# Output-projection weight preparation moved into the last attention quad, and the final residual add moved from GpSimd to VectorE

A Trainium2 kernel in raw Bass, reviewed for correctness before it was run.

## The reference

~~~python
import numpy as np
import jax
import jax.numpy as jnp
def _softmax(x, axis=-1):
    return jax.nn.softmax(x, axis=axis)
def _gelu(x):
    return jax.nn.gelu(x, approximate=True)
def _silu(x):
    return jax.nn.silu(x)
def _sigmoid(x):
    return jax.nn.sigmoid(x)
def _layernorm(x, axis=-1, eps=1e-05):
    m = jnp.mean(x, axis=axis, keepdims=True)
    v = jnp.var(x, axis=axis, keepdims=True)
    return (x - m) / jnp.sqrt(v + eps)
def _scatter_add(tgt, idx, src, axis=0):
    return tgt.at[idx].add(src)
def _segment_sum(src, seg, n):
    return jax.ops.segment_sum(src, seg, n)
kernel_name = 'mk_recurrent_d1_jaxref_r8_23be85'
def setup_inputs(seed: int=0):
    np.random.seed(seed)
    _w = jnp.asarray
    def _L0_attn_setup():
        import jax, jax.numpy as jnp
        import numpy as np
        import math
        D_MODEL = 512
        N_HEADS = 32
        HEAD_DIM = D_MODEL // N_HEADS
        CLIP_QKV = 8.0
        ALIBI_BIAS_MAX = 8
        LN_EPS = 1e-05
        def _alibi_slopes(total_num_heads: int, alibi_bias_max: int) -> jnp.ndarray:
            next_p2 = 2 ** math.ceil(math.log2(total_num_heads))
            m = jnp.arange(1, next_p2 + 1, dtype=jnp.float32) * (alibi_bias_max / next_p2)
            slopes = 1.0 / jnp.power(2.0, m)
            if next_p2 != total_num_heads:
                slopes = jnp.concatenate([slopes[1::2], slopes[::2]])[:total_num_heads]
            return slopes
        def _layer_norm(x, w, b):
            mu = jnp.mean(x, axis=-1, keepdims=True)
            var = jnp.var(x, axis=-1, keepdims=True)
            return (x - mu) * jax.lax.rsqrt(var + LN_EPS) * w + b
        key = jax.random.key(seed)
        k0, k1, k2 = jax.random.split(key, 3)
        B, S = (2, 256)
        return {'hidden_states': jax.random.normal(k0, (B, S, D_MODEL), dtype=jnp.float32), 'w_qkv': jax.random.normal(k1, (3 * D_MODEL, D_MODEL), dtype=jnp.float32) * 0.02, 'q_ln_w': jnp.ones((D_MODEL,), jnp.float32), 'q_ln_b': jnp.zeros((D_MODEL,), jnp.float32), 'k_ln_w': jnp.ones((D_MODEL,), jnp.float32), 'k_ln_b': jnp.zeros((D_MODEL,), jnp.float32), 'w_out': jax.random.normal(k2, (D_MODEL, D_MODEL), dtype=jnp.float32) * 0.02}
    _L0_attn_in = _L0_attn_setup()
    def _L0_ffn_setup():
        import jax, jax.numpy as jnp
        import numpy as np
        B_, S, D_IN, D_OUT = (4, 256, 512, 512)
        N, RANK, ALPHA = (8, 16, 32)
        SCALE = ALPHA / RANK
        key = jax.random.key(seed)
        kx, ka, kb, kw, kbias = jax.random.split(key, 5)
        x = jax.random.normal(kx, (B_, S, D_IN), dtype=jnp.float32)
        lora_A = jax.random.normal(ka, (N, RANK, D_IN), dtype=jnp.float32) * (1.0 / np.sqrt(D_IN))
        lora_B = jax.random.normal(kb, (N, D_OUT, RANK), dtype=jnp.float32) * (1.0 / np.sqrt(RANK))
        W = jax.random.normal(kw, (D_OUT, D_IN), dtype=jnp.float32) * (1.0 / np.sqrt(D_IN))
        bias = jax.random.normal(kbias, (D_OUT,), dtype=jnp.float32) * 0.01
        lora_weights = jnp.full((N,), 1.0 / N, dtype=jnp.float32)
        return {'x': x, 'lora_A': lora_A, 'lora_B': lora_B, 'W': W, 'bias': bias, 'lora_weights': lora_weights}
    _L0_ffn_in = _L0_ffn_setup()
    _d = {'L0_attn_hidden_states': _L0_attn_in['hidden_states'], 'L0_attn_w_qkv': _L0_attn_in['w_qkv'], 'L0_attn_q_ln_w': _L0_attn_in['q_ln_w'], 'L0_attn_q_ln_b': _L0_attn_in['q_ln_b'], 'L0_attn_k_ln_w': _L0_attn_in['k_ln_w'], 'L0_attn_k_ln_b': _L0_attn_in['k_ln_b'], 'L0_attn_w_out': _L0_attn_in['w_out'], 'L0_ffn_lora_A': _L0_ffn_in['lora_A'], 'L0_ffn_lora_B': _L0_ffn_in['lora_B'], 'L0_ffn_W': _L0_ffn_in['W'], 'L0_ffn_bias': _L0_ffn_in['bias'], 'L0_ffn_lora_weights': _L0_ffn_in['lora_weights']}
    _x0 = _d['L0_attn_hidden_states']
    _d['L0_attn_hidden_states'] = jax.random.normal(jax.random.fold_in(jax.random.key(seed), 1), (2, 1024, 512), dtype=_x0.dtype)
    del _x0
    return _d
def reference(L0_attn_hidden_states, L0_attn_w_qkv, L0_attn_q_ln_w, L0_attn_q_ln_b, L0_attn_k_ln_w, L0_attn_k_ln_b, L0_attn_w_out, L0_ffn_lora_A, L0_ffn_lora_B, L0_ffn_W, L0_ffn_bias, L0_ffn_lora_weights):
    def _L0_attn_ref(hidden_states, w_qkv, q_ln_w, q_ln_b, k_ln_w, k_ln_b, w_out):
        import jax, jax.numpy as jnp
        import numpy as np
        import math
        D_MODEL = 512
        N_HEADS = 32
        HEAD_DIM = D_MODEL // N_HEADS
        CLIP_QKV = 8.0
        ALIBI_BIAS_MAX = 8
        LN_EPS = 1e-05
        def _alibi_slopes(total_num_heads: int, alibi_bias_max: int) -> jnp.ndarray:
            next_p2 = 2 ** math.ceil(math.log2(total_num_heads))
            m = jnp.arange(1, next_p2 + 1, dtype=jnp.float32) * (alibi_bias_max / next_p2)
            slopes = 1.0 / jnp.power(2.0, m)
            if next_p2 != total_num_heads:
                slopes = jnp.concatenate([slopes[1::2], slopes[::2]])[:total_num_heads]
            return slopes
        def _layer_norm(x, w, b):
            mu = jnp.mean(x, axis=-1, keepdims=True)
            var = jnp.var(x, axis=-1, keepdims=True)
            return (x - mu) * jax.lax.rsqrt(var + LN_EPS) * w + b
        B, S, D = hidden_states.shape
        qkv = jnp.einsum('bsd,ed->bse', hidden_states, w_qkv)
        qkv = jnp.clip(qkv, -CLIP_QKV, CLIP_QKV)
        q, k, v = jnp.split(qkv, 3, axis=-1)
        q = _layer_norm(q, q_ln_w, q_ln_b)
        k = _layer_norm(k, k_ln_w, k_ln_b)
        q = q.reshape(B, S, N_HEADS, HEAD_DIM)
        k = k.reshape(B, S, N_HEADS, HEAD_DIM)
        v = v.reshape(B, S, N_HEADS, HEAD_DIM)
        scale = HEAD_DIM ** (-0.5)
        scores = jnp.einsum('bqhd,bkhd->bhqk', q, k) * scale
        pos = jnp.arange(S)
        rel = pos[None, :] - pos[:, None]
        slopes = _alibi_slopes(N_HEADS, ALIBI_BIAS_MAX)
        bias = slopes[:, None, None] * rel.astype(jnp.float32)
        causal = rel <= 0
        scores = jnp.where(causal[None, None], scores + bias[None], -jnp.inf)
        probs = jax.nn.softmax(scores, axis=-1)
        attn = jnp.einsum('bhqk,bkhd->bqhd', probs, v).reshape(B, S, D)
        return jnp.einsum('bsd,ed->bse', attn, w_out)
    def _L0_ffn_ref(x, lora_A, lora_B, W, bias, lora_weights):
        import jax, jax.numpy as jnp
        import numpy as np
        B_, S, D_IN, D_OUT = (4, 256, 512, 512)
        N, RANK, ALPHA = (8, 16, 32)
        SCALE = ALPHA / RANK
        h = jnp.einsum('bsd,nrd->nbsr', x, lora_A)
        coef = (SCALE * lora_weights)[:, None, None]
        lora_out = jnp.einsum('nbsr,nor->bso', h, lora_B * coef)
        base = jnp.einsum('bsd,od->bso', x, W) + bias
        return base + lora_out
    x = L0_attn_hidden_states
    xn = _layernorm(x, axis=-1)
    s = _L0_attn_ref(xn, L0_attn_w_qkv, L0_attn_q_ln_w, L0_attn_q_ln_b, L0_attn_k_ln_w, L0_attn_k_ln_b, L0_attn_w_out)
    g = _silu(_L0_ffn_ref(xn, L0_ffn_lora_A, L0_ffn_lora_B, L0_ffn_W, L0_ffn_bias, L0_ffn_lora_weights))
    x = x + s * g
    return x
_drawn_inputs = setup_inputs
def setup_inputs(seed=0):
    import zlib
    import numpy as np
    out = dict(_drawn_inputs(seed))
    spreads = {'L0_attn_q_ln_w': (1.0, 0.6),
     'L0_attn_q_ln_b': (0.0, 0.8),
     'L0_attn_k_ln_w': (1.0, 0.6),
     'L0_attn_k_ln_b': (0.0, 2.0),
     'L0_ffn_lora_weights': (0.125, 0.6)}
    factors = {'L0_ffn_bias': 64.0}
    for name, (base, spread) in spreads.items():
        noise = np.random.default_rng([zlib.crc32(name.encode()), seed]).standard_normal(out[name].shape)
        drawn = base * np.exp(spread * noise) if base else spread * noise
        out[name] = jnp.asarray(drawn.astype(out[name].dtype))
    for name, factor in factors.items():
        out[name] = (out[name] * factor).astype(out[name].dtype)
    return out
~~~

## The kernel before

This version passed the check below.

Parts that the change does not touch are left out, as marked.

~~~python
from contextlib import ExitStack
import concourse.bass as bass
from concourse import mybir
F32 = mybir.dt.float32
F32R = mybir.dt.float32r
BF16 = mybir.dt.bfloat16
ALU = mybir.AluOpType
ACT = mybir.ActivationFunctionType
AX = mybir.AxisListType
P = 128
B, S, D = 2, 1024, 512
H = 32
HD = D // H
DC = D // P
TILES = B * S // P
GT = 4
GROUPS = TILES // GT
SB = S // P
CLIP = 8.0
LN_EPS = 1e-5
NR, LR = 8, 16
LORA_SCALE = 32 / LR
QH = 4
QUADS = B * H // QH
BUFS = 3
PARTS = 3
N_ALIBI = 4 * PARTS
TERMS = [(0, 0), (0, 1), (0, 2), (1, 0), (1, 1), (2, 0)]
R_DOT = N_ALIBI
R_MAX = R_DOT + len(TERMS) * HD
K_MAX = R_MAX
K_EXP = R_MAX + PARTS
CW = 512
MASKED = -1e30
UNITS = [(c, kb) for c in range(2) for kb in range(4 * (c + 1))]
NU = len(UNITS)
# ... lines 37 to 49 left out
PIECES = max_pieces()
NP = len(PIECES)
# ... lines 52 to 69 left out
PV_COLS = 4.3
EARLY = 1.02
SLOTS = piece_schedule()
# ... lines 73 to 77 left out
def build(nc, x_in, w_qkv, q_w, q_b, k_w, k_b, w_out, lora_a, lora_b, ffn_w, ffn_bias, lora_w, alibi, out):
    with ExitStack() as ctx:
        sem = lambda name: ctx.enter_context(nc.semaphore(name))
        sb = lambda name, shape, dt: ctx.enter_context(nc.sbuf_tensor(name, shape, dt))
        scratch = {(t, part): nc.dram_tensor(f"{t}{part + 1}_scratch", [B, D, S], BF16, kind="Internal").ap()
                   for t in "qk" for part in range(PARTS)}
        bank = [ctx.enter_context(nc.psum_tensor(f"bank{i}", [P, 512], F32)) for i in range(4)]
        score_t = ctx.enter_context(nc.psum_tensor("score_t", [P, 4, 512], F32))
        v_all = sb("v_all", [P, QUADS, SB, QH * HD], F32)
        z_all = sb("z_all", [P, TILES, D], F32)
        ident = sb("ident", [P, P], F32)
        ident_b = sb("ident_b", [P, P], BF16)
        mask_b = sb("mask_b", [P, P], BF16)
        project_stage(nc, sem, bank, score_t, scratch, v_all, z_all, ident, ident_b, mask_b,
                      x_in, w_qkv, q_w, q_b, k_w, k_b, lora_a, lora_b, ffn_w, ffn_bias, lora_w)
        attn = v_all
        attend_stage(nc, sem, bank, score_t, scratch, alibi, v_all, ident, ident_b, mask_b, attn)
        combine_stage(nc, sem, bank, x_in, w_out, z_all, attn, ident, out)
def project_stage(nc, sem, bank, score_t, scratch, v_all, z_all, ident, ident_b, mask_b,
                  x_in, w_qkv, q_w, q_b, k_w, k_b, lora_a, lora_b, ffn_w, ffn_bias, lora_w):
    WG = 4
    with ExitStack() as ctx:
        sb = lambda name, shape, dt: ctx.enter_context(nc.sbuf_tensor(name, shape, dt))
        wt_hi = sb("wt_hi", [P, DC, WG * D], F32R)
        wt_lo = sb("wt_lo", [P, DC, WG * D], F32R)
        w_raw = [sb(f"w_raw{i}", [P, 4, D], F32) for i in range(2)]
        xt = sb("xt", [P, GT, D], F32)
# ... lines 105 to 163 left out
        UP = 4
        SMALL = 16 * (1 + DC + 2 + 4 * DC)
# ... lines 166 to 177 left out
        with nc.Block() as block:
# ... lines 179 to 217 left out
            def _(pool):
# ... lines 219 to 230 left out
                def unit(n, par, k, pair_par):
                    pool.wait_ge(qk_p1, n + 1)
                    pool.tensor_tensor(rest[par][:, :, :], full[par][:, :, :], part[0][par][:, :, :], ALU.subtract).then_inc(qk_rest, 1)
                    pool.wait_ge(qk_p2, n + 1)
                    pool.tensor_tensor(part[2][par][:, :, :], rest[par][:, :, :], part[1][par][:, :, :], ALU.subtract).then_inc(qk_p3, 1)
                def body(g, first, last):
                    for t in range(GT):
# ... lines 238 to 242 left out
            def _(act):
                act.sem_inc(qk_full, FULL0)
                for n in range(WG * DC):
                    g, dc = n // DC, n % DC
                    act.wait_ge(w_turned, n + 1)
                    act.activation(wt_hi[:, dc, g * D:(g + 1) * D], qk_bank[n % 2][:, :], ACT.Copy).then_inc(w_hi_done, 1)
                def x_deviation(n):
                    act.wait_ge(x_stat, n + 1)
                    act.activation(sd[:, 2:3], mv[:, 2, 1:2], ACT.Sqrt, bias=eps[:, 0:1]).then_inc(x_sd, 1)
                def x_split(n, par):
                    act.wait_ge(x_turned, n + 1)
                    act.activation(xT_hi[par][:, :, :], turn_bank[par][:, :].rearrange("p (c t) -> p c t", c=DC),
                                   ACT.Copy).then_inc(x_hi, 1)
                act.wait_ge(consts, 7)
                x_deviation(0)
# ... lines 258 to 260 left out
                def unit(n, par, k, pair_par):
# ... lines 262 to 269 left out
                    act.wait_ge(qk_full, 2 * n + 2 + FULL0)
                    act.activation(part[0][par][:, :, :], full[par][:, :, :], ACT.Copy).then_inc(qk_p1, 1)
                def body(g, first, last):
                    for t in range(GT):
# ... lines 274 to 286 left out
            def _(pe):
                pe.wait_ge(consts, 7)
                def turn_weights(n):
# ... lines 290 to 299 left out
                    else:
                        pe.wait_ge(lbt_ready, 1)
                        pe.matmul(dst[:, :], la[:, dc * P:(dc + 1) * P], lbt[:, :], start=True, stop=False)
                        for t in range(4):
                            mm = pe.matmul(dst[:, t * P:(t + 1) * P], w_raw[g % 2][:, t, dc * P:(dc + 1) * P], ident[:, :],
                                           start=False, stop=(t == 3))
                    mm.then_inc(w_turned, 1)
                def turn_x(n, t):
                    pe.wait_ge(x_norm, n + 1)
                    for c in range(DC):
                        mm = pe.transpose(turn_bank[t % 2][:, c * P:(c + 1) * P], xt[:, t, c * P:(c + 1) * P], ident[:, :])
                    mm.then_inc(x_turned, 1)
                def project(n, t, which, signal):
                    wcols = slice(which * D, (which + 1) * D)
                    terms = [(xT_hi, wt_hi), (xT_hi, wt_lo), (xT_lo, wt_hi)]
                    for j, (a, w) in enumerate(terms):
                        for c in range(DC):
                            mm = pe.matmul(out_bank[which], a[t % 2][:, c, :], w[:, c, wcols],
                                           start=(j == 0 and c == 0), stop=(j == 2 and c == DC - 1))
                    mm.then_inc(signal, 1)
                pe.wait_ge(lb_scaled, 1)
                for t in range(DC):
                    mm = pe.transpose(turn_bank[1][:, t * P:(t + 1) * P], lb[:, t, :], ident[:, :])
                mm.then_inc(lb_turned, 1)
                for n in range(WG * DC):
                    turn_weights(n)
# ... lines 326 to 329 left out
                def unit(n, par, k, pair_par):
                    pe.wait_ge(qk_norm, (n >> 2) * 2 + 2)
                    pe.wait_ge(qk_full, 2 * n - 2 + FULL0)
                    for x in range(2):
                        c = 2 * (k % 2) + x
                        for t in range(2):
                            mm = pe.transpose(qk_bank[par][:, (2 * x + t) * P:(2 * x + t + 1) * P],
                                              qk[pair_par][:, k // 2, t, c * P:(c + 1) * P], ident[:, :])
                    mm.then_inc(qk_turned, 1)
                def body(g, first, last):
                    for t in range(GT):
# ... lines 341 to 363 left out
            def _(v):
# ... lines 365 to 377 left out
                for n in range(WG * DC):
                    g, dc = n // DC, n % DC
                    v.wait_ge(w_hi_done, n + 1)
                    v.tensor_tensor(wt_lo[:, dc, g * D:(g + 1) * D], qk_bank[n % 2][:, :],
                                    wt_hi[:, dc, g * D:(g + 1) * D].bitcast(F32), ALU.subtract).then_inc(w_lo_done, 1)
                CHAIN = 5
                chained = [0]
# ... lines 385 to 388 left out
                def stats(slot, src, base):
                    chain(v.bn_stats(st[:, slot, :], src), base)
                    v.sem_inc(waited, 1)
                    return v.bn_aggr(mv[:, slot, :], st[:, slot, :])
                def x_stats(t, k, base):
                    v.wait_ge(x_in_sem[t], 16 * k)
                    stats(2, xt[:, t, :], base).then_inc(x_stat, 1)
                def x_normalise(n, t, base):
                    v.wait_ge(x_sd, n + 1)
                    chain(v.reciprocal(rs[:, 2:3], sd[:, 2:3]), base)
                    v.tensor_scalar(xt[:, t, :], xt[:, t, :], mv[:, 2, 0:1], rs[:, 2:3], ALU.subtract, ALU.mult).then_inc(x_norm, 1)
                def x_split(n, par):
                    v.wait_ge(x_hi, n + 1)
                    v.tensor_tensor(xT_lo[par][:, :, :], turn_bank[par][:, :].rearrange("p (c t) -> p c t", c=DC),
                                    xT_hi[par][:, :, :].bitcast(F32), ALU.subtract).then_inc(x_lo, 1)
                x_stats(0, 1, 0)
                x_normalise(0, 0, 0)
# ... lines 406 to 410 left out
                def body(g, first, last):
                    for t in range(GT):
# ... lines 413 to 421 left out
                        for i, ready in ((0, q_out), (1, k_out)):
                            v.wait_ge(ready, n + 1)
                            v.tensor_scalar(pair[:, i, t % 2, :], out_bank[i], -CLIP, CLIP, ALU.max, ALU.min).then_inc(qk_clip, 1)
                            v.wait_ge(qk_clip, 2 * n + i + 3)
                            agg = stats(i, pair[:, i, t % 2, :], base)
# ... lines 427 to 434 left out
                        dst = vt[:, bass.ds(half, 1), :, bass.ds((g % 2) * GT + t, 1), :].rearrange("p a m k f -> p (a m k) f")
                        v.tensor_scalar(dst, out_bank[2].rearrange("p (m f) -> p m f", f=QH * HD), -CLIP, CLIP,
                                        ALU.max, ALU.min).then_inc(v_done, 1)
                        if nxt:
# ... lines 439 to 441 left out
                        for i in range(2):
                            ins = v.tensor_scalar(pair[:, i, t % 2, :], pair[:, i, t % 2, :], mv[:, i, 0:1], rs[:, i:i + 1],
                                                  ALU.subtract, ALU.mult)
                        ins.then_inc(qk_norm, 1)
                        v.wait_ge(z_out, n + 1)
                        v.tensor_tensor(z_all[:, bass.ds(n, 1), :].rearrange("p a d -> p (a d)"), out_bank[3], bias_bc[:, :],
                                        ALU.add).then_inc(z_done, 1)
                groups(v, body)
                for k in range(UP):
                    part2((2 * GROUPS - 1) * UP + k, k % 2, k, 1)
def attend_stage(nc, sem, bank, score_t, scratch, alibi, v_all, ident, ident_b, mask_b, attn):
    with ExitStack() as ctx:
        sb = lambda name, shape, dt: ctx.enter_context(nc.sbuf_tensor(name, shape, dt))
        qT = [sb(f"qT{i}", [P, QH, S], BF16) for i in range(BUFS)]
        kT = [sb(f"kT{i}", [P, QH, S], BF16) for i in range(BUFS)]
        vq = [sb(f"vq{i}", [P, SB, QH, 32], F32) for i in range(BUFS)]
        prob = [sb(f"prob{i}", [P, QH, CW], F32) for i in range(3)]
        oT = [sb(f"oT{i}", [P, CW], F32) for i in range(2)]
        top = sb("top", [P, 2, SB, QH], F32)
        mrest = sb("mrest", [P, 4, QH], F32)
        msplit = [sb(f"msplit{i}", [P, 4, QH, PARTS], BF16) for i in range(2)]
        mrow = [sb(f"mrow{i}", [QH * PARTS, CW], BF16) for i in range(2)]
        inv = sb("inv", [P, 4, QH], F32)
        ones = sb("ones", [PARTS, QH, S], BF16)
        alibi_b = alibi.bitcast(BF16)
        score_q = [bank[0], bank[1]]
        out_t = bank[2]
        turn = bank[3]
        turn_b = turn[:, :].bitcast(BF16)
        loaded = [sem(f"qk_loaded{i}") for i in range(BUFS)]
        ones_set = sem("ones_set")
        ones_in = sem("ones_in")
        quad_free = sem("quad_free")
        v_copied = sem("v_copied")
        piece_out = sem("piece_out")
        piece_max = sem("piece_max")
        top_done = sem("top_done")
        m_split = [sem(f"m_split{c}") for c in range(2)]
        m_chain = sem("m_chain")
        v_filled = sem("v_filled")
        turned = sem("turned")
        turn_free = sem("turn_free")
        m_rows = [sem(f"m_rows{c}") for c in range(2)]
        m_in = [sem(f"m_in{c}") for c in range(2)]
        st_out = sem("st_out")
        exp_done = sem("exp_done")
        pv_done = sem("pv_done")
        o_taken = sem("o_taken")
        inv_done = sem("inv_done")
        o_norm = sem("o_norm")
        HU = 2 * NU
        LOADS = 16 * 2 * (len(TERMS) + 1)
        EXP0, PIECE0, PV0, FREE0, ROWS0, TURN0 = 2, 2, 3, 2, 64, 1
        def quads(eng, step):
            with eng.Fori(0, QUADS // BUFS - 1) as i:
                for s in range(BUFS):
                    step(i * BUFS + s, s, i, BUFS)
            for n in range(QUADS - QUADS % BUFS - BUFS, QUADS):
                step(n, n % BUFS, n // BUFS, QUADS - 1 - n)
        with nc.Block() as block:
            @block.sync
            def _(sp):
                def load(n, s):
                    for tile, t in ((kT[s], 1), (qT[s], 0)):
                        sp.dma_start(tile[0:N_ALIBI, :, :], alibi_b[t].rearrange("(m h) r s -> m r h s", h=QH)[bass.ds(n % (H // QH), 1)]
                                     .rearrange("a r h s -> (a r) h s")).then_inc(loaded[s], 16)
                        for k, term in enumerate(TERMS):
                            src = scratch["qk"[t], term[t]].rearrange("b (m h d) s -> (b m) d h s", h=QH, d=HD)
                            r0 = R_DOT + HD * k
                            sp.dma_start(tile[r0:r0 + HD, :, :], src[bass.ds(n, 1)].rearrange("a d h s -> (a d) h s"))\
                              .then_inc(loaded[s], 16)
                def send_rows(s, c):
                    for h in range(QH):
                        sp.dma_start(qT[s][R_MAX:K_EXP, h, c * CW:(c + 1) * CW], mrow[c][PARTS * h:PARTS * (h + 1), :])\
                          .then_inc(m_in[c], 16)
                load(0, 0)
                sp.wait_ge(ones_set, 1)
                for s in range(BUFS):
                    sp.dma_start(kT[s][R_MAX:K_EXP, :, :], ones[:, :, :]).then_inc(ones_in, 16)
                load(1, 1)
                sp.wait_ge(m_rows[0], 1)
                send_rows(0, 0)
                def step(n, s, i, left):
                    sp.wait_ge(m_rows[1], n + 1)
                    send_rows(s, 1)
                    if left >= 2:
                        sp.wait_ge(quad_free, n + FREE0)
                        load(n + 2, (s + 2) % BUFS)
                    if left >= 1:
                        sp.wait_ge(m_rows[0], n + 2)
                        send_rows((s + 1) % BUFS, 0)
                quads(sp, step)
                sp.wait_ge(m_in[0], 64 * QUADS)
                sp.wait_ge(m_in[1], 64 * QUADS + ROWS0)
            @block.gpsimd
            def _(pool):
                pool.sem_inc(m_in[1], ROWS0)
                pool.memset(ones[:, :, :], 1.0).then_inc(ones_set, 1)
                for i in range(BUFS):
# ... lines 541 to 545 left out
                copy_v(0, 0)
                def step(n, s, i, left):
                    if left:
                        pool.wait_ge(quad_free, n - 1 + FREE0)
# ... lines 550 to 552 left out
            def _(act):
                act.sem_inc(exp_done, EXP0)
                def maxima_rows(c, wait_rows, use):
                    act.wait_ge(turned, use)
                    if wait_rows is not None:
                        act.wait_ge(m_in[c], wait_rows)
                    act.activation(mrow[c][:, :], turn_b[0:QH * PARTS, 0:CW], ACT.Copy).then_inc(m_rows[c], 1)
                maxima_rows(0, None, 1)
                def take_output(n, c):
                    last_unit = 4 * (c + 1) - 1 if c == 0 else NU - 1
                    act.wait_ge(pv_done, n * NU + last_unit + 1 + PV0)
                    act.activation(oT[c][:, :], out_t[:, :], ACT.Copy).then_inc(o_taken, 1)
                def step(n, s, i, left):
                    for u, (c, kb) in enumerate(UNITS):
                        _, w = unit_cols(c, kb)
                        for j in range(2):
                            act.wait_ge(st_out, n * HU + 2 * u + j + 1)
                            if j == 0:
                                act.wait_ge(pv_done, n * NU + u - 2 + PV0)
                            act.activation(prob[u % 3][:, 2 * j:2 * j + 2, 0:w], score_t[:, 2 * j:2 * j + 2, 0:w],
                                           ACT.Exp).then_inc(exp_done, 1)
                        if u == U_M1:
                            maxima_rows(1, n * 64 + ROWS0, n * 4 + 2)
                        if u == U_M0 and left:
                            maxima_rows(0, n * 64 + 64, n * 4 + 3)
                        if u == 4:
                            take_output(n, 0)
                    take_output(n, 1)
                quads(act, step)
            @block.tensor
            def _(pe):
                pe.sem_inc(pv_done, PV0)
                pe.sem_inc(quad_free, FREE0)
                def piece(q, s, p):
                    qb, kc, h0, nh, w = PIECES[p]
                    pe.wait_ge(piece_max, q * NP + p - 1 + PIECE0)
                    dst = score_q[p % 2]
                    for x in range(nh):
                        h = h0 + x
                        mm = pe.matmul(dst[:, x * w:(x + 1) * w], qT[s][0:K_MAX, h, qb * P:(qb + 1) * P],
                                       kT[s][0:K_MAX, h, kc * CW:kc * CW + w], start=True, stop=(kc != qb // 4))
                        if kc == qb // 4:
                            mm = pe.matmul(dst[:, (x + 1) * w - P:(x + 1) * w], ident_b[:, :], mask_b[:, :],
                                           start=False, stop=True)
                    mm.then_inc(piece_out, 1)
                def turn_maxima(c, q):
                    pe.wait_ge(m_split[c], q + 1)
                    for b in range(4):
                        mm = pe.transpose(turn_b[0:QH * PARTS, b * P:(b + 1) * P],
                                          msplit[c][:, b, :, :].rearrange("p h x -> p (h x)"), ident_b[:, :])
                    mm.then_inc(turned, 1)
                def turn_output(n, c):
                    pe.wait_ge(o_taken, 2 * n + c + 1)
                    for b in range(4):
                        mm = pe.transpose(turn[:, b * P:(b + 1) * P], oT[c][:, b * P:(b + 1) * P], ident[:, :])
                        if c == 1 and b == 0:
                            mm.then_inc(quad_free, 1)
                    mm.then_inc(turned, 1)
                def exponents(n, s, u, j):
                    c, kb = UNITS[u]
                    q0, w = unit_cols(c, kb)
                    pe.wait_ge(exp_done, n * HU + 2 * u + j - 1 + EXP0)
                    for h in range(2 * j, 2 * j + 2):
                        mm = pe.matmul(score_t[:, h, 0:w], kT[s][0:K_EXP, h, kb * P:(kb + 1) * P],
                                       qT[s][0:K_EXP, h, q0:q0 + w], start=True, stop=not is_diag(c, kb))
                        if is_diag(c, kb):
                            mm = pe.matmul(score_t[:, h, 0:P], mask_b[:, :], ident_b[:, :], start=False, stop=True)
                    mm.then_inc(st_out, 1)
                def apply_v(n, s, u):
                    c, kb = UNITS[u]
                    q0, w = unit_cols(c, kb)
                    pe.wait_ge(exp_done, n * HU + 2 * u + 2 + EXP0)
                    for h in range(QH):
                        mm = pe.matmul(out_t[32 * h:32 * h + 32, q0 - CW * c:q0 - CW * c + w], vq[s][:, kb, h, :],
                                       prob[u % 3][:, h, 0:w], start=(kb == 0), stop=(kb == 4 * (c + 1) - 1))
                    mm.then_inc(pv_done, 1)
                pe.wait_ge(loaded[0], LOADS)
                for p in range(NP):
                    piece(0, 0, p)
                turn_maxima(0, 0)
                pe.wait_ge(ones_in, 16 * BUFS)
                def step(n, s, i, left):
                    pe.wait_ge(m_in[0], n * 64 + 64)
                    pe.wait_ge(v_copied, n + 1)
                    nxt = (s + 1) % BUFS
                    def pieces(slot):
                        if left:
                            for p in slot_pieces(slot):
                                piece(n + 1, nxt, p)
                    for u in range(NU):
                        if UNITS[u] == (1, 0):
                            pe.wait_ge(m_in[1], n * 64 + 64 + ROWS0)
                        exponents(n, s, u, 0)
                        if left and u == 0:
                            pe.wait_ge(loaded[nxt], (i + 1 + (s + 1) // BUFS) * LOADS)
                        pieces(3 * u)
                        exponents(n, s, u, 1)
                        pieces(3 * u + 1)
                        if u == U_M1:
                            pe.wait_ge(m_rows[0], n + 1)
                            pe.wait_ge(turn_free, n * 2 + TURN0)
                            turn_maxima(1, n)
                        if u == U_M0 and left:
                            pe.wait_ge(m_rows[1], n + 1)
                            turn_maxima(0, n + 1)
                        if u >= 1:
                            if u == 5:
                                pe.wait_ge(o_taken, 2 * n + 1)
                            apply_v(n, s, u - 1)
                        pieces(3 * u + 2)
                        if u == U_O0:
                            if left:
                                pe.wait_ge(m_rows[0], n + 2)
                            else:
# ... lines 667 to 674 left out
            def _(v):
                v.sem_inc(piece_max, PIECE0)
                v.sem_inc(turn_free, TURN0)
                def maxima(q, p):
                    qb, kc, h0, nh, w = PIECES[p]
                    v.wait_ge(piece_out, q * NP + p + 1)
                    v.tensor_reduce(top[:, kc, qb, h0:h0 + nh], score_q[p % 2][:, 0:nh * w].rearrange("p (h w) -> p h w", w=w),
                                    AX.X, ALU.max).then_inc(piece_max, 1)
                def split(q, c, pieces):
                    v.wait_ge(piece_max, q * NP + pieces + PIECE0)
                    if c == 1:
                        v.tensor_tensor(top[:, 0, 4:8, :], top[:, 0, 4:8, :], top[:, 1, 4:8, :], ALU.max).then_inc(top_done, 1)
# ... lines 687 to 696 left out
                    v.wait_ge(m_chain, k + 3)
                    v.tensor_tensor(three, mrest[:, :, :], two, ALU.subtract).then_inc(m_split[c], 1)
                def normalise(n, c, use):
                    v.wait_ge(turned, use)
# ... lines 701 to 704 left out
                    v.tensor_tensor(dst, o[:, :, :, 0:HD], inv[:, :, :].unsqueeze(3).broadcast_to([P, 4, QH, HD]),
                                    ALU.mult).then_inc(turn_free, 1)
                for p in range(NP):
                    maxima(0, p)
                    if p == NP0 - 1:
                        split(0, 0, NP0)
                split(0, 1, NP)
                def step(n, s, i, left):
                    def pieces(slot):
                        if left:
                            for p in slot_pieces(slot):
                                maxima(n + 1, p)
                                if p == NP0 - 1:
                                    split(n + 1, 0, NP0)
                    for u in range(NU):
                        for k in range(3):
                            pieces(3 * u + k)
                        if u == U_O0:
                            normalise(n, 0, n * 4 + (4 if left else 3))
                    pieces(3 * NU)
                    if left:
                        split(n + 1, 1, NP)
                    normalise(n, 1, n * 4 + (5 if left else 4))
                quads(v, step)
def combine_stage(nc, sem, bank, x_in, w_out, z_all, attn, ident, out):
    with ExitStack() as ctx:
        sb = lambda name, shape, dt: ctx.enter_context(nc.sbuf_tensor(name, shape, dt))
        wo_raw = sb("wo_raw", [P, 4, D], F32)
        wo_hi = sb("wo_hi", [P, DC, D], F32R)
        wo_lo = sb("wo_lo", [P, DC, D], F32R)
        at = [sb(f"at{i}", [P, D], F32) for i in range(2)]
        aT_hi = [sb(f"aT_hi{i}", [P, DC, P], F32R) for i in range(2)]
        aT_lo = [sb(f"aT_lo{i}", [P, DC, P], F32R) for i in range(2)]
        xc = [sb(f"xc{i}", [P, D], F32) for i in range(2)]
        gate = [sb(f"gate{i}", [P, D], F32) for i in range(2)]
        prod = [sb(f"prod{i}", [P, D], F32) for i in range(2)]
        y = [sb(f"y{i}", [P, D], F32) for i in range(2)]
        turn_bank, out_bank = [bank[0], bank[1]], [bank[2], bank[3]]
        wo_in = sem("wo_in")
        wo_turned = sem("wo_turned")
        wo_hi_done = sem("wo_hi_done")
        wo_lo_done = sem("wo_lo_done")
        x_loaded = [sem(f"xc_loaded{i}") for i in range(2)]
        staged = sem("staged")
        a_turned = sem("a_turned")
        a_hi = sem("a_hi")
        a_lo = sem("a_lo")
        projected = sem("projected")
        gated = sem("gated")
        multiplied = sem("multiplied")
        y_done = sem("y_done")
        y_stored = [sem(f"y_stored{i}") for i in range(2)]
        xr = x_in.rearrange("b (t p) d -> (b t) p d", p=P)
        yr = out.rearrange("b (t p) d -> (b t) p d", p=P)
        av = attn[:, :, :, :].rearrange("p (b m) k f -> p b m k f", b=B)
        TB = 4
        A0, Y0, MUL0 = 1, 2, 2
        def tiles(eng, step):
            with eng.Fori(0, TILES // TB - 1) as i:
                for t in range(TB):
                    step(i * TB + t, i, t, TB)
            i = TILES // TB - 1
            for t in range(TB):
                step(i * TB + t, i, t, TB - 1 - t)
        with nc.Block() as block:
            @block.sync
            def _(sp):
                sp.dma_start(wo_raw[:, :, :], w_out.rearrange("(t p) d -> p t d", p=P)).then_inc(wo_in, 16)
                for t in range(2):
                    sp.dma_start(xc[t][:, :], xr[t]).then_inc(x_loaded[t], 16)
                def step(n, i, t, left):
                    sp.wait_ge(y_done, n + 1 + Y0)
                    sp.dma_start(yr[bass.ds(n, 1)].rearrange("a p d -> (a p) d"), y[t % 2][:, :]).then_inc(y_stored[t % 2], 16)
                    if left >= 2:
                        sp.dma_start(xc[t % 2][:, :], xr[bass.ds(n + 2, 1)].rearrange("a p d -> (a p) d")).then_inc(x_loaded[t % 2], 16)
                tiles(sp, step)
                for t in range(2):
                    sp.wait_ge(y_stored[t], 16 * TILES // 2 + 16)
            @block.gpsimd
            def _(pool):
                pool.sem_inc(y_done, Y0)
                for t in range(2):
                    pool.sem_inc(y_stored[t], 16)
                def stage(n, i, t):
                    half = (i >> 1) % B
                    pool.tensor_copy(at[t % 2][:, :].rearrange("p (m f) -> p m f", f=QH * HD),
                                     av[:, bass.ds(half, 1), :, bass.ds((i % 2) * TB + t, 1), :]
                                     .rearrange("p a m k f -> p (a m k) f")).then_inc(staged, 1)
                stage(0, 0, 0)
                def step(n, i, t, left):
                    if left:
                        pool.wait_ge(a_turned, n + A0)
                        stage(n + 1, i + (t + 1) // TB, (t + 1) % TB)
                    pool.wait_ge(multiplied, n + 1 + MUL0)
                    pool.wait_ge(x_loaded[t % 2], (i * 2 + t // 2) * 16 + 16)
                    pool.wait_ge(y_stored[t % 2], (i * 2 + t // 2) * 16 + 16)
                    pool.tensor_tensor(y[t % 2][:, :], prod[t % 2][:, :], xc[t % 2][:, :], ALU.add).then_inc(y_done, 1)
                tiles(pool, step)
            @block.scalar
            def _(act):
                for dc in range(DC):
                    act.wait_ge(wo_turned, dc + 1)
                    act.activation(wo_hi[:, dc, :], out_bank[dc % 2][:, :], ACT.Copy).then_inc(wo_hi_done, 1)
                def cut(n, t):
                    act.wait_ge(a_turned, n + 1 + A0)
                    act.activation(aT_hi[t % 2][:, :, :], turn_bank[t % 2][:, :].rearrange("p (c t) -> p c t", c=DC),
                                   ACT.Copy).then_inc(a_hi, 1)
                cut(0, 0)
                def step(n, i, t, left):
                    act.wait_ge(y_done, n - 1 + Y0)
                    act.activation(gate[t % 2][:, :], z_all[:, bass.ds(n, 1), :].rearrange("p a d -> p (a d)"),
                                   ACT.Silu).then_inc(gated, 1)
                    if left:
                        cut(n + 1, t + 1)
                tiles(act, step)
            @block.tensor
            def _(pe):
                pe.wait_ge(wo_in, 16)
                pe.sem_inc(a_turned, A0)
                for dc in range(DC):
                    if dc >= 2:
                        pe.wait_ge(wo_hi_done, dc - 1)
                        pe.wait_ge(wo_lo_done, dc - 1)
                    for t in range(4):
                        mm = pe.transpose(out_bank[dc % 2][:, t * P:(t + 1) * P], wo_raw[:, t, dc * P:(dc + 1) * P], ident[:, :])
                    mm.then_inc(wo_turned, 1)
                def turn_tile(n, t):
                    pe.wait_ge(staged, n + 1)
                    for c in range(DC):
                        mm = pe.transpose(turn_bank[t % 2][:, c * P:(c + 1) * P], at[t % 2][:, c * P:(c + 1) * P], ident[:, :])
                    mm.then_inc(a_turned, 1)
                turn_tile(0, 0)
                pe.wait_ge(wo_hi_done, DC)
                pe.wait_ge(wo_lo_done, DC)
                def step(n, i, t, left):
                    if left:
                        turn_tile(n + 1, t + 1)
                    pe.wait_ge(a_hi, n + 1)
                    pe.wait_ge(a_lo, n + 1)
                    pe.wait_ge(multiplied, n - 1 + MUL0)
                    for j, (a, w) in enumerate([(aT_hi, wo_hi), (aT_hi, wo_lo), (aT_lo, wo_hi)]):
                        for c in range(DC):
                            mm = pe.matmul(out_bank[t % 2][:, :], a[t % 2][:, c, :], w[:, c, :],
                                           start=(j == 0 and c == 0), stop=(j == 2 and c == DC - 1))
                    mm.then_inc(projected, 1)
                tiles(pe, step)
            @block.vector
            def _(v):
                v.sem_inc(multiplied, MUL0)
                for dc in range(DC):
                    v.wait_ge(wo_hi_done, dc + 1)
                    v.tensor_tensor(wo_lo[:, dc, :], out_bank[dc % 2][:, :], wo_hi[:, dc, :].bitcast(F32), ALU.subtract)\
                     .then_inc(wo_lo_done, 1)
                def cut(n, t):
                    v.wait_ge(a_hi, n + 1)
                    v.tensor_tensor(aT_lo[t % 2][:, :, :], turn_bank[t % 2][:, :].rearrange("p (c t) -> p c t", c=DC),
                                    aT_hi[t % 2][:, :, :].bitcast(F32), ALU.subtract).then_inc(a_lo, 1)
                cut(0, 0)
                def step(n, i, t, left):
                    if left:
                        cut(n + 1, t + 1)
                    v.wait_ge(projected, n + 1)
                    v.wait_ge(gated, n + 1)
                    v.wait_ge(y_done, n - 1 + Y0)
                    v.tensor_tensor(prod[t % 2][:, :], out_bank[t % 2][:, :], gate[t % 2][:, :], ALU.mult).then_inc(multiplied, 1)
                tiles(v, step)
_INS = ['L0_attn_hidden_states', 'L0_attn_w_qkv', 'L0_attn_q_ln_w', 'L0_attn_q_ln_b', 'L0_attn_k_ln_w', 'L0_attn_k_ln_b',
        'L0_attn_w_out', 'L0_ffn_lora_A', 'L0_ffn_lora_B', 'L0_ffn_W', 'L0_ffn_bias', 'L0_ffn_lora_weights']
def alibi_rows():
    import numpy as _np
    slopes = (_np.float32(1.0) / _np.power(_np.float32(2.0), _np.arange(1, H + 1, dtype=_np.float32) * _np.float32(8 / H)))
    pos = _np.arange(S, dtype=_np.float32)
    one = _np.ones(S, _np.float32)
    rows = _np.empty((2, H, N_ALIBI, S), _np.float32)
    for h in range(H):
        left = _np.float32(slopes[h])
        for x in range(PARTS):
            s = (left.reshape(1).view(_np.uint32) & _np.uint32(0xFFFF0000)).view(_np.float32)[0]
            left = left - s
            for y, p in enumerate((pos - pos % P, pos % P)):
                r = 4 * x + 2 * y
# ... lines 886 to 888 left out
def kernel(**inputs):
# ... lines 890 to 895 left out
    for name in _INS:
        a = _np.ascontiguousarray(inputs[name])
        arrays[f"in_{name}_dram"] = a
        args.append(nc.dram_tensor(f"in_{name}_dram", a.shape, _mybir.dt.from_np(a.dtype), kind="ExternalInput").ap())
    rows = alibi_rows()
    arrays["alibi_dram"] = rows
    args.append(nc.dram_tensor("alibi_dram", rows.shape, _mybir.dt.uint16, kind="ExternalInput").ap())
    args.append(nc.dram_tensor("out_0_dram", (B, S, D), _mybir.dt.float32, kind="ExternalOutput").ap())
# ... lines 904 to 907 left out
~~~

## The change

The transposed high and low halves of `w_out` are now prepared during the last attention quad, where the two score banks no longer hold maxima pieces, instead of at the head of the combine stage. `wo_hi` and `wo_lo` live in the outer scope so that the combine stage starts directly on its tiles. The combine stage also lets VectorE add the residual right after the gate product, which removes a hand-over to GpSimd for every tile. GpSimd is left with staging only.

~~~diff
--- before.py
+++ after.py
@@ -90,10 +90,12 @@
         mask_b = sb("mask_b", [P, P], BF16)
         project_stage(nc, sem, bank, score_t, scratch, v_all, z_all, ident, ident_b, mask_b,
                       x_in, w_qkv, q_w, q_b, k_w, k_b, lora_a, lora_b, ffn_w, ffn_bias, lora_w)
         attn = v_all
-        attend_stage(nc, sem, bank, score_t, scratch, alibi, v_all, ident, ident_b, mask_b, attn)
-        combine_stage(nc, sem, bank, x_in, w_out, z_all, attn, ident, out)
+        wo_hi = sb("wo_hi", [P, DC, D], F32R)
+        wo_lo = sb("wo_lo", [P, DC, D], F32R)
+        attend_stage(nc, sem, bank, score_t, scratch, alibi, v_all, ident, ident_b, mask_b, attn, w_out, wo_hi, wo_lo)
+        combine_stage(nc, sem, bank, x_in, wo_hi, wo_lo, z_all, attn, ident, out)
 def project_stage(nc, sem, bank, score_t, scratch, v_all, z_all, ident, ident_b, mask_b,
                   x_in, w_qkv, q_w, q_b, k_w, k_b, lora_a, lora_b, ffn_w, ffn_bias, lora_w):
     WG = 4
     with ExitStack() as ctx:
@@ -448,9 +450,9 @@
                                         ALU.add).then_inc(z_done, 1)
                 groups(v, body)
                 for k in range(UP):
                     part2((2 * GROUPS - 1) * UP + k, k % 2, k, 1)
-def attend_stage(nc, sem, bank, score_t, scratch, alibi, v_all, ident, ident_b, mask_b, attn):
+def attend_stage(nc, sem, bank, score_t, scratch, alibi, v_all, ident, ident_b, mask_b, attn, w_out, wo_hi, wo_lo):
     with ExitStack() as ctx:
         sb = lambda name, shape, dt: ctx.enter_context(nc.sbuf_tensor(name, shape, dt))
         qT = [sb(f"qT{i}", [P, QH, S], BF16) for i in range(BUFS)]
         kT = [sb(f"kT{i}", [P, QH, S], BF16) for i in range(BUFS)]
@@ -462,8 +464,9 @@
         msplit = [sb(f"msplit{i}", [P, 4, QH, PARTS], BF16) for i in range(2)]
         mrow = [sb(f"mrow{i}", [QH * PARTS, CW], BF16) for i in range(2)]
         inv = sb("inv", [P, 4, QH], F32)
         ones = sb("ones", [PARTS, QH, S], BF16)
+        wo_raw = sb("wo_raw", [P, 4, D], F32)
         alibi_b = alibi.bitcast(BF16)
         score_q = [bank[0], bank[1]]
         out_t = bank[2]
         turn = bank[3]
@@ -487,12 +490,16 @@
         exp_done = sem("exp_done")
         pv_done = sem("pv_done")
         o_taken = sem("o_taken")
         inv_done = sem("inv_done")
-        o_norm = sem("o_norm")
+        wo_in = sem("wo_loaded")
+        wo_turned = sem("wo_turned")
+        wo_hi_done = sem("wo_hi_done")
+        wo_lo_done = sem("wo_lo_done")
         HU = 2 * NU
         LOADS = 16 * 2 * (len(TERMS) + 1)
         EXP0, PIECE0, PV0, FREE0, ROWS0, TURN0 = 2, 2, 3, 2, 64, 1
+        wo_unit = {1: 0, 3: 1, 5: 2, 7: 3}
         def quads(eng, step):
             with eng.Fori(0, QUADS // BUFS - 1) as i:
                 for s in range(BUFS):
                     step(i * BUFS + s, s, i, BUFS)
@@ -518,8 +525,9 @@
                 sp.wait_ge(ones_set, 1)
                 for s in range(BUFS):
                     sp.dma_start(kT[s][R_MAX:K_EXP, :, :], ones[:, :, :]).then_inc(ones_in, 16)
                 load(1, 1)
+                sp.dma_start(wo_raw[:, :, :], w_out.rearrange("(t p) d -> p t d", p=P)).then_inc(wo_in, 16)
                 sp.wait_ge(m_rows[0], 1)
                 send_rows(0, 0)
                 def step(n, s, i, left):
                     sp.wait_ge(m_rows[1], n + 1)
@@ -570,8 +578,12 @@
                             if j == 0:
                                 act.wait_ge(pv_done, n * NU + u - 2 + PV0)
                             act.activation(prob[u % 3][:, 2 * j:2 * j + 2, 0:w], score_t[:, 2 * j:2 * j + 2, 0:w],
                                            ACT.Exp).then_inc(exp_done, 1)
+                        if left == 0 and u in wo_unit:
+                            dc = wo_unit[u]
+                            act.wait_ge(wo_turned, dc + 1)
+                            act.activation(wo_hi[:, dc, :], score_q[dc % 2][:, :], ACT.Copy).then_inc(wo_hi_done, 1)
                         if u == U_M1:
                             maxima_rows(1, n * 64 + ROWS0, n * 4 + 2)
                         if u == U_M0 and left:
                             maxima_rows(0, n * 64 + 64, n * 4 + 3)
@@ -625,8 +637,17 @@
                     for h in range(QH):
                         mm = pe.matmul(out_t[32 * h:32 * h + 32, q0 - CW * c:q0 - CW * c + w], vq[s][:, kb, h, :],
                                        prob[u % 3][:, h, 0:w], start=(kb == 0), stop=(kb == 4 * (c + 1) - 1))
                     mm.then_inc(pv_done, 1)
+                def turn_out_weights(dc):
+                    if dc == 0:
+                        pe.wait_ge(wo_in, 16)
+                        pe.wait_ge(piece_max, QUADS * NP + PIECE0)
+                    if dc >= 2:
+                        pe.wait_ge(wo_lo_done, dc - 1)
+                    for t in range(4):
+                        mm = pe.transpose(score_q[dc % 2][:, t * P:(t + 1) * P], wo_raw[:, t, dc * P:(dc + 1) * P], ident[:, :])
+                    mm.then_inc(wo_turned, 1)
                 pe.wait_ge(loaded[0], LOADS)
                 for p in range(NP):
                     piece(0, 0, p)
                 turn_maxima(0, 0)
@@ -647,8 +668,10 @@
                             pe.wait_ge(loaded[nxt], (i + 1 + (s + 1) // BUFS) * LOADS)
                         pieces(3 * u)
                         exponents(n, s, u, 1)
                         pieces(3 * u + 1)
+                        if left == 0 and u in wo_unit:
+                            turn_out_weights(wo_unit[u])
                         if u == U_M1:
                             pe.wait_ge(m_rows[0], n + 1)
                             pe.wait_ge(turn_free, n * 2 + TURN0)
                             turn_maxima(1, n)
@@ -718,33 +741,31 @@
                                     split(n + 1, 0, NP0)
                     for u in range(NU):
                         for k in range(3):
                             pieces(3 * u + k)
+                        if left == 0 and u in wo_unit:
+                            dc = wo_unit[u]
+                            v.wait_ge(wo_hi_done, dc + 1)
+                            v.tensor_tensor(wo_lo[:, dc, :], score_q[dc % 2][:, :], wo_hi[:, dc, :].bitcast(F32), ALU.subtract)\
+                             .then_inc(wo_lo_done, 1)
                         if u == U_O0:
                             normalise(n, 0, n * 4 + (4 if left else 3))
                     pieces(3 * NU)
                     if left:
                         split(n + 1, 1, NP)
                     normalise(n, 1, n * 4 + (5 if left else 4))
                 quads(v, step)
-def combine_stage(nc, sem, bank, x_in, w_out, z_all, attn, ident, out):
+def combine_stage(nc, sem, bank, x_in, wo_hi, wo_lo, z_all, attn, ident, out):
     with ExitStack() as ctx:
         sb = lambda name, shape, dt: ctx.enter_context(nc.sbuf_tensor(name, shape, dt))
-        wo_raw = sb("wo_raw", [P, 4, D], F32)
-        wo_hi = sb("wo_hi", [P, DC, D], F32R)
-        wo_lo = sb("wo_lo", [P, DC, D], F32R)
         at = [sb(f"at{i}", [P, D], F32) for i in range(2)]
         aT_hi = [sb(f"aT_hi{i}", [P, DC, P], F32R) for i in range(2)]
         aT_lo = [sb(f"aT_lo{i}", [P, DC, P], F32R) for i in range(2)]
         xc = [sb(f"xc{i}", [P, D], F32) for i in range(2)]
         gate = [sb(f"gate{i}", [P, D], F32) for i in range(2)]
         prod = [sb(f"prod{i}", [P, D], F32) for i in range(2)]
         y = [sb(f"y{i}", [P, D], F32) for i in range(2)]
         turn_bank, out_bank = [bank[0], bank[1]], [bank[2], bank[3]]
-        wo_in = sem("wo_in")
-        wo_turned = sem("wo_turned")
-        wo_hi_done = sem("wo_hi_done")
-        wo_lo_done = sem("wo_lo_done")
         x_loaded = [sem(f"xc_loaded{i}") for i in range(2)]
         staged = sem("staged")
         a_turned = sem("a_turned")
         a_hi = sem("a_hi")
@@ -768,9 +789,8 @@
                 step(i * TB + t, i, t, TB - 1 - t)
         with nc.Block() as block:
             @block.sync
             def _(sp):
-                sp.dma_start(wo_raw[:, :, :], w_out.rearrange("(t p) d -> p t d", p=P)).then_inc(wo_in, 16)
                 for t in range(2):
                     sp.dma_start(xc[t][:, :], xr[t]).then_inc(x_loaded[t], 16)
                 def step(n, i, t, left):
                     sp.wait_ge(y_done, n + 1 + Y0)
@@ -781,11 +801,8 @@
                 for t in range(2):
                     sp.wait_ge(y_stored[t], 16 * TILES // 2 + 16)
             @block.gpsimd
             def _(pool):
-                pool.sem_inc(y_done, Y0)
-                for t in range(2):
-                    pool.sem_inc(y_stored[t], 16)
                 def stage(n, i, t):
                     half = (i >> 1) % B
                     pool.tensor_copy(at[t % 2][:, :].rearrange("p (m f) -> p m f", f=QH * HD),
                                      av[:, bass.ds(half, 1), :, bass.ds((i % 2) * TB + t, 1), :]
@@ -794,18 +811,11 @@
                 def step(n, i, t, left):
                     if left:
                         pool.wait_ge(a_turned, n + A0)
                         stage(n + 1, i + (t + 1) // TB, (t + 1) % TB)
-                    pool.wait_ge(multiplied, n + 1 + MUL0)
-                    pool.wait_ge(x_loaded[t % 2], (i * 2 + t // 2) * 16 + 16)
-                    pool.wait_ge(y_stored[t % 2], (i * 2 + t // 2) * 16 + 16)
-                    pool.tensor_tensor(y[t % 2][:, :], prod[t % 2][:, :], xc[t % 2][:, :], ALU.add).then_inc(y_done, 1)
                 tiles(pool, step)
             @block.scalar
             def _(act):
-                for dc in range(DC):
-                    act.wait_ge(wo_turned, dc + 1)
-                    act.activation(wo_hi[:, dc, :], out_bank[dc % 2][:, :], ACT.Copy).then_inc(wo_hi_done, 1)
                 def cut(n, t):
                     act.wait_ge(a_turned, n + 1 + A0)
                     act.activation(aT_hi[t % 2][:, :, :], turn_bank[t % 2][:, :].rearrange("p (c t) -> p c t", c=DC),
                                    ACT.Copy).then_inc(a_hi, 1)
@@ -818,25 +828,15 @@
                         cut(n + 1, t + 1)
                 tiles(act, step)
             @block.tensor
             def _(pe):
-                pe.wait_ge(wo_in, 16)
                 pe.sem_inc(a_turned, A0)
-                for dc in range(DC):
-                    if dc >= 2:
-                        pe.wait_ge(wo_hi_done, dc - 1)
-                        pe.wait_ge(wo_lo_done, dc - 1)
-                    for t in range(4):
-                        mm = pe.transpose(out_bank[dc % 2][:, t * P:(t + 1) * P], wo_raw[:, t, dc * P:(dc + 1) * P], ident[:, :])
-                    mm.then_inc(wo_turned, 1)
                 def turn_tile(n, t):
                     pe.wait_ge(staged, n + 1)
                     for c in range(DC):
                         mm = pe.transpose(turn_bank[t % 2][:, c * P:(c + 1) * P], at[t % 2][:, c * P:(c + 1) * P], ident[:, :])
                     mm.then_inc(a_turned, 1)
                 turn_tile(0, 0)
-                pe.wait_ge(wo_hi_done, DC)
-                pe.wait_ge(wo_lo_done, DC)
                 def step(n, i, t, left):
                     if left:
                         turn_tile(n + 1, t + 1)
                     pe.wait_ge(a_hi, n + 1)
@@ -850,12 +850,11 @@
                 tiles(pe, step)
             @block.vector
             def _(v):
                 v.sem_inc(multiplied, MUL0)
-                for dc in range(DC):
-                    v.wait_ge(wo_hi_done, dc + 1)
-                    v.tensor_tensor(wo_lo[:, dc, :], out_bank[dc % 2][:, :], wo_hi[:, dc, :].bitcast(F32), ALU.subtract)\
-                     .then_inc(wo_lo_done, 1)
+                v.sem_inc(y_done, Y0)
+                for t in range(2):
+                    v.sem_inc(y_stored[t], 16)
                 def cut(n, t):
                     v.wait_ge(a_hi, n + 1)
                     v.tensor_tensor(aT_lo[t % 2][:, :, :], turn_bank[t % 2][:, :].rearrange("p (c t) -> p c t", c=DC),
                                     aT_hi[t % 2][:, :, :].bitcast(F32), ALU.subtract).then_inc(a_lo, 1)
@@ -864,10 +863,13 @@
                     if left:
                         cut(n + 1, t + 1)
                     v.wait_ge(projected, n + 1)
                     v.wait_ge(gated, n + 1)
-                    v.wait_ge(y_done, n - 1 + Y0)
                     v.tensor_tensor(prod[t % 2][:, :], out_bank[t % 2][:, :], gate[t % 2][:, :], ALU.mult).then_inc(multiplied, 1)
+                    v.wait_ge(multiplied, n + 1 + MUL0)
+                    v.wait_ge(x_loaded[t % 2], (i * 2 + t // 2) * 16 + 16)
+                    v.wait_ge(y_stored[t % 2], (i * 2 + t // 2) * 16 + 16)
+                    v.tensor_tensor(y[t % 2][:, :], prod[t % 2][:, :], xc[t % 2][:, :], ALU.add).then_inc(y_done, 1)
                 tiles(v, step)
 _INS = ['L0_attn_hidden_states', 'L0_attn_w_qkv', 'L0_attn_q_ln_w', 'L0_attn_q_ln_b', 'L0_attn_k_ln_w', 'L0_attn_k_ln_b',
         'L0_attn_w_out', 'L0_ffn_lora_A', 'L0_ffn_lora_B', 'L0_ffn_W', 'L0_ffn_bias', 'L0_ffn_lora_weights']
 def alibi_rows():
~~~

## The check

The check is the build for the chip, then a run in the instruction-level simulator with its race detector on. The run must end, and the outputs must be finite and agree with the reference within bounds. The ways it can end:

A. it passes
B. a data race: two accesses to the same memory (SBUF, PSUM or DRAM) that nothing orders, a PSUM bank conflict among them
C. a semaphore race: a wait that different increments can meet, or an increment or clear that is not ordered with a wait and can change what the wait sees
D. deadlock or hang: instructions wait on each other for ever, whether the build finds the cycle, the simulator stops, or the run times out
E. NaN or inf turns up in an output or on the way
F. wrong values: finite, but they differ from the reference by more than the check allows
G. a read of memory that was never written or still holds another tile's data, or an access out of bounds
H. the build refuses the kernel: no space, an operand or instruction that the hardware rules do not allow, or a check of the builder such as low-precision accumulation
I. the chip stops the program with an error

## The review, before the run

**Banks 0 and 1 in the last quad.** With `left == 0` no pieces run, so `score_q` is idle once the last maxima are taken. PE guards its first write with `pe.wait_ge(piece_max, QUADS * NP + PIECE0)`. The bias is 2 and each of the 16 quads adds NP, so this is exactly every `tensor_reduce`. For dc 1 the same wait precedes it in PE order. For dc 2 and 3, `wo_lo_done >= dc - 1` covers VectorE's read of the same bank. It also covers ScalarE's read, because VectorE waited on `wo_hi_done` before that read. Dropping the direct `wo_hi_done` wait is therefore sound by transitivity. ScalarE and VectorE never read one bank together.

**Order of the new work.** All three engines use `wo_unit = {1: 0, 3: 1, 5: 2, 7: 3}` under `left == 0`, which holds only for n = 15.
- At u = 1, PE issues both exponent halves, then the transpose. ScalarE exponentiates, then copies. VectorE waits for the copy.
- At u = 5, PE needs `wo_lo_done >= 1`, which VectorE gives at u = 1. At u = 7 it needs 2, given at u = 3.
- `take_output(n, 0)` sits at ScalarE's u = 4, before the u = 5 copy, so PE's `o_taken` wait at u = 5 is met.
- `turn_maxima(1, n)` follows the weight transpose within a unit, and `maxima_rows(1, ...)` follows the copy, in the same relative order.
- VectorE's `normalise(n, 0, ...)` comes after any weight work of its unit, and that work needs only earlier PE work. No cycle appears.

**`wo_raw` and `wo_in`.** One DMA, one 16-count, waited by PE before dc 0. The buffer is read only by PE.

**Space.** `v_all` and `z_all` take 64 KiB, `wo_hi` and `wo_lo` 16 KiB, `qT` and `kT` 48 KiB, `vq` 12 KiB, `prob` 24 KiB, `oT` 4 KiB, `ones` 8 KiB, `wo_raw` 8 KiB, and the rest about 4 KiB. That is about 188 KiB per partition. The Trainium skill's SBUF page leaves about 208 KiB usable. `wo_hi` and `wo_lo` are allocated after `project_stage` returns, so that stage does not grow.

**Stage boundary.** PE in the combine stage no longer waits for `wo_hi_done` or `wo_lo_done`. It relies on the end of the attention Block. GpSimd's first `stage(0, 0, 0)` already read `attn` on that footing. The last weight work is at u = 7 of 12.

**Combine counts.**
- `y_done`: 2 at the start, then one per tile, all from VectorE. SP waits for n+1+2, ScalarE for n-1+2.
- `y_stored`: 16 from VectorE, then 16 per store. VectorE's wait is 16·(n//2)+16, so store n-2 has landed before y is rewritten. SP's final 144 is 8·16+16.
- `x_loaded`: tile n needs 16·(n//2+1), which matches. Load n+2 follows y(n), so one load per semaphore is in flight.
- `multiplied`: `n + 1 + MUL0` orders the product before the add that reads it on the same engine.

**Place of least trust.** `v.wait_ge(y_done, n - 1 + Y0)` was removed, so `prod[t % 2]` is overwritten by tile n after the add of tile n-2 read it. VectorE still waits `gated >= n + 1`. ScalarE issued that gate only after `y_done >= n - 1 + Y0`, which means y(n-2) had completed. The overwrite is ordered across engines. The `gate` buffer is covered by the same wait, and the output banks by PE's unchanged `multiplied` wait.

**Combine deadlock.** The chain moves forward.

**Other.** `o_norm` has no use in the visible code; a use in an unshown line would stop the build. Semaphore names stay unique and there is one fewer. The weight dtypes, the f32r split and the fp32 add are unchanged.

Chances: A 91%, B 3%, C 1.5%, D 1.5%, E 0.3%, F 0.7%, G 0.5%, H 1.3%, I 0.2%.

Forecast: A

## The result

The version passed the check.

## Which parts matter

Each of these was run through the same check:

- the change without its part at lines 574 to 722 (from `if u == U_M1:`) of the kernel before: read memory that it had not written, or went out of bounds ("RuntimeError: Attempt to read data for sbuf tensor wo_hi (id: 44) accessed memory that's potentially conflicting with /   - wt_hi (line 102, ")

## Why

**Weight halves complete before any read.** `DC` is 4. The map `{1: 0, 3: 1, 5: 2, 7: 3}` names each chunk once, and each chunk writes all 512 columns of `wo_hi[:, dc, :]` and `wo_lo[:, dc, :]`. In `quads` the looped steps get `left = 3`, and the unrolled tail runs n = 12 to 15 with `left` 3, 2, 1, 0. So `left == 0` emits the work once, in quad 15.

The run with this part left out decides that it is needed. The simulator refused a read of `wo_hi` because its bytes conflicted with `wt_hi`. `wo_hi` therefore lies on space the projection stage released, and with that part gone nothing else filled it. By the same reasoning, a map missing its last unit would leave a quarter of `wo_hi` unwritten (not run).

**Score banks taken over.** The last readers are the maxima reductions. PE waits `piece_max >= QUADS * NP + PIECE0`, the two starting counts plus every reduction of all 16 quads. Since the pieces of quad 15 are issued during quad 14, the wait can be met. A threshold without `PIECE0` would be met two reductions early (not run).

**Banks shared by chunks 0 and 2, 1 and 3.** For `dc >= 2`, PE waits `wo_lo_done >= dc - 1`. VectorE raised that count only after `v.wait_ge(wo_hi_done, dc + 1)` and its own read of the bank. One wait thus covers ScalarE's read as well, and the old direct wait on `wo_hi_done` could go. A wait one lower would let PE overwrite a bank being read (not run).

**No cycle in quad 15.** Each engine does the weight work in the same units. Within a unit PE transposes, then ScalarE copies, then VectorE subtracts. PE's later chunks need only subtractions two weight units back. `take_output(n, 0)` comes in ScalarE's unit 4, ahead of its weight copy in unit 5, so PE's `o_taken` wait in unit 5 can be met.

**Stage boundary.** The combine stage has no wait of its own on the weights. It rests on the attention Block ending first, as the reads of `attn` already did.

**Residual add on VectorE.** The starting increments of `y_done` and `y_stored` moved to VectorE with the add. All `y_done` increments now come from one engine in program order, and the `y_stored` offset precedes VectorE's own waits. Left on GpSimd, they would still have come before VectorE's adds, through the first staging copy and the waits on `staged`, `a_turned` and `a_hi` that follow from it (not run).

`v.wait_ge(multiplied, n + 1 + MUL0)` separates the product from the add that reads it. The removed `y_done` wait is replaced through `gated`: ScalarE runs gate n only after `act.wait_ge(y_done, n - 1 + Y0)`, and VectorE waits for that gate before it rewrites `prod[t % 2]`. The store of tile n-2 is covered by `y_stored >= 16·(n//2) + 16`.

**Not settled.** Only the whole weight block was taken out. No run removes a single wait, so the pass shows that the set of waits is enough for this check, not that each is needed. How much time the move saves is not shown.

## On a chip

The pass says nothing of speed: the add on VectorE now has two SBUF inputs while GpSimd's staging copy reads SBUF, and the Trainium skill's SBUF page says such a pair blocks one another on the shared port, which costs time but not correctness. Whether the chip rounds the float32r halves as the simulator does rests on nothing shown.

## The review in hindsight

The forecast was right. The deciding step was the treatment of the removed wait: "ScalarE issued that gate only after `y_done >= n - 1 + Y0`, which means y(n-2) had completed." That found the path through another engine that replaces a deleted wait. The bank argument, that VectorE waited on `wo_hi_done` before its read, did the same for PE.

One real gap remains. The review treated the new outer allocation as a space question, saying it comes "after `project_stage` returns". It did not draw the other consequence, that `wo_hi` may inherit the bytes of `wt_hi`. It listed the chunks of `wo_unit` without stating that 0 to 3 cover all of `DC`. The run without the weight block shows that the combine reads depend on these writes.

## What to carry to other kernels

When preparation work moves into an earlier stage, check that the moved code writes the whole buffer exactly once on the one trip that emits it: a buffer allocated after a stage has freed its memory can sit on that stage's old bytes, and the run without the block was refused for that. When a wait is deleted, look for another engine's wait that already contains it, and name both lines. When an operation moves to another engine, check that its semaphore's starting increments are still ordered with the new engine's waits and increments, and that a wait still stands between dependent instructions; the Trainium skill's VectorE page says that same-engine order alone does not make a read after a write safe.
